# A change to a kernel

A Trainium2 kernel in raw Bass. Each change is traced through the code before it is run; then its result is given, and at the end why.

## The inputs

From the reference program:

~~~python
kernel_name = 'mk_cond_seq_d4_seqx_r2_28f49e'
~~~

The reference program's inputs, by name, type and shape:

~~~text
x: float32 [8, 512, 512]
cond_2048: float32 [8, 1024]
cond_1024: float32 [8, 512]
mask_BxS_ik0: int32 [8, 512]
mask_BxSx1_fk1: float32 [8, 512, 1]
mask_BxS_ff1: float32 [8, 512]
L0_cond_norm_scale: float32 [512]
L0_cond_norm_bias: float32 [512]
L0_cond_Wq: float32 [512, 512]
L0_cond_bq: float32 [512]
L0_cond_Wk: float32 [512, 512]
L0_cond_bk: float32 [512]
L0_cond_Wv: float32 [512, 512]
L0_cond_bv: float32 [512]
L0_cond_film_emb_W: float32 [1024, 1024]
L0_cond_film_emb_b: float32 [1024]
L0_cond_film_norm_scale: float32 [512]
L0_cond_film_norm_bias: float32 [512]
L0_cond_film_out_W: float32 [512, 512]
L0_cond_film_out_b: float32 [512]
L1_cond_ln_w: float32 [512]
L1_cond_ln_b: float32 [512]
L1_cond_Wq: float32 [512, 512]
L1_cond_bq: float32 [512]
L1_cond_Wk: float32 [512, 512]
L1_cond_bk: float32 [512]
L1_cond_Wv: float32 [512, 512]
L1_cond_bv: float32 [512]
L1_cond_W_emb: float32 [1024, 1024]
L1_cond_b_emb: float32 [1024]
L1_cond_ln2_w: float32 [512]
L1_cond_ln2_b: float32 [512]
L1_cond_W_out: float32 [512, 512]
L1_cond_b_out: float32 [512]
L2_cond_norm_w: float32 [512]
L2_cond_norm_b: float32 [512]
L2_cond_q_w: float32 [512, 512]
L2_cond_q_b: float32 [512]
L2_cond_k_w: float32 [512, 512]
L2_cond_k_b: float32 [512]
L2_cond_v_w: float32 [512, 512]
L2_cond_v_b: float32 [512]
L2_cond_emb_w: float32 [1024, 1024]
L2_cond_emb_b: float32 [1024]
L2_cond_sb_norm_w: float32 [512]
L2_cond_sb_norm_b: float32 [512]
L2_cond_out_w: float32 [512, 512]
L2_cond_out_b: float32 [512]
L3_cond_norm1_g: float32 [512]
L3_cond_norm1_b: float32 [512]
L3_cond_norm2_g: float32 [512]
L3_cond_norm2_b: float32 [512]
L3_cond_Wx: float32 [1024, 512]
L3_cond_bx: float32 [1024]
L3_cond_Wz: float32 [1024, 512]
L3_cond_bz: float32 [1024]
L3_cond_Wf: float32 [512, 1024]
L3_cond_bf: float32 [512]
L3_cond_Wada: float32 [1536, 1024]
L3_cond_bada: float32 [1536]
L3_cond_Wc1: float32 [1024, 1024]
L3_cond_bc1: float32 [1024]
L3_cond_Wc2: float32 [1024, 1024]
L3_cond_bc2: float32 [1024]
L3_cond_Wdbc1: float32 [96, 1024]
L3_cond_Wdt1: float32 [1024, 64]
L3_cond_bdt1: float32 [1024]
L3_cond_Alog1: float32 [1024, 16]
L3_cond_Dp1: float32 [1024]
L3_cond_Wdbc2: float32 [96, 1024]
L3_cond_Wdt2: float32 [1024, 64]
L3_cond_bdt2: float32 [1024]
L3_cond_Alog2: float32 [1024, 16]
L3_cond_Dp2: float32 [1024]
~~~

## The kernel

This version passes the check below. Parts that the changes do not touch are left out, as marked.

~~~python
import concourse.bass as bass
from concourse import mybir
from contextlib import ExitStack
F32 = mybir.dt.float32
I32 = mybir.dt.int32
ALU = mybir.AluOpType
ACT = mybir.ActivationFunctionType
AX = mybir.AxisListType
P = 128
B = 8
T = 512
D = 512
E = 1024
N = 16
R = 64
TT = T // P
DT = D // P
# ... lines 18 to 21 left out
NW, NB, BQ, BK, FS, FH, N2W, N2B = range(8)
# ... lines 23 to 25 left out
        self.plan, self.first, self.by, self.per = plan, {}, [], {}
        for name, n, engine in plan:
            self.first[name] = len(self.by)
            self.by += [engine] * n
        for engine in set(self.by):
# ... lines 31 to 35 left out
        at = self.first[name] + k
        engine = self.by[at]
        return engine, (b + 1) * self.per[engine] + self.by[: at + 1].count(engine)
    def before(self, b, name, k, ring):
        at = self.first[name] + k - ring
# ... lines 41 to 43 left out
        engine = self.by[at + self.n]
        return engine, b * self.per[engine] + self.by[: at + self.n + 1].count(engine)
def absent(stages, eng, semaphore, by, b, first, n=1):
    plan = stages.plan
    at = [i[0] for i in plan].index(first)
    count = lambda part: sum(k for _, k, engine in part if by in ("pe", engine))
    if not count(plan[at:at + n]):
        return
    before = (b + 1) * count(plan) + count(plan[:at])
# ... lines 53 to 65 left out
def prologue(nc, sems, d, mod_all, banks, ahead):
    PIECES, LAG = 9, 5
    with ExitStack() as ctx:
        sb = lambda n, s, t=F32: ctx.enter_context(nc.sbuf_tensor("pro_" + n, s, t))
        sem = lambda n: sems.take("pro_" + n)
        ident, x, xn, w_qk = ahead["ident"], ahead["x"], ahead["xn"], ahead["w"][0:2]
# ... lines 72 to 86 left out
        rows = [sb(f"rows{i}", [P, 512]) for i in range(2)]
# ... lines 88 to 110 left out
        with nc.Block() as block:
# ... lines 112 to 168 left out
            def _(pe):
# ... lines 170 to 206 left out
                def bias(s, h):
# ... lines 208 to 265 left out
            def _(dve):
# ... lines 267 to 276 left out
                col = lambda l, v: cols[:, l, v * DT:(v + 1) * DT].unsqueeze(2).broadcast_to([P, DT, B])
                def modulation(i):
# ... lines 279 to 286 left out
                    gain, shift = mod_all["gain"][:, l, :, :], mod_all["shift"][:, l, :, :]
# ... lines 288 to 344 left out
def attention_layer(nc, sems, d, mod_all, banks, layer, x_in, x_out, ahead):
    H = (16, 8, 16)[layer]
    dh = D // H
# ... lines 348 to 358 left out
        return banks[(4 if name in ("V", "YT", "K", "Q") else 0) + k]
    pre = f"l{layer}_"
    HG = 4
    NG = H // HG
    UNITS = TT * H
    with ExitStack() as ctx:
        sb = lambda n, s, t=F32: ctx.enter_context(nc.sbuf_tensor(pre + n, s, t))
        sem = lambda n: sems.take(pre + n)
        w, ident, xn = ahead["w"], ahead["ident"], ahead["xn"]
        cols = sb("cols", [P, 8 * DT])
        rows = sb("rows", [P, 3, D])
# ... lines 370 to 377 left out
        xn_t = sb("xn_t", [P, DT, T])
        k_t = sb("k_t", [P, DT, T])
        v_tm = sb("v_tm", [P, TT, D])
        q_t = sb("q_t", [P, DT, T])
# ... lines 382 to 391 left out
        if linear:
# ... lines 393 to 395 left out
            h_t = sb("h_t", [P, DT, T])
            attn = sb("attn", [P, DT, P])
        else:
            prob = sb("prob", [P, 2 * HG, T])
            prob_t = sb("prob_t", [P, 2, HG, TT, T])
            y_t = sb("y_t", [P, DT, T])
            y, h_t = prob[:, 0:TT, :], prob[:, TT:2 * TT, :]
# ... lines 403 to 421 left out
        pt_full, pt_ready, pv_done, y_drained = sem("pt_full"), sem("pt_ready"), sem("pv_done"), sem("y_drained")
        x_turned, x_moved, k_turned, k_moved = sem("x_turned"), sem("x_moved"), sem("k_turned"), sem("k_moved")
        xn_t_ready = sem("xn_t_ready")
        def wait_bank(pe, b, name, k):
            if linear:
                engine, count = st.before(b, name, k, 8)
# ... lines 428 to 438 left out
        def wait_drained(b, name, k):
            engine, count = st.drained(b, name, k)
            return drained[engine], count
# ... lines 442 to 504 left out
        def attention_act(act, b):
            def exps(g):
                for i in range(HG):
                    u = g * HG + i
                    act.wait_ge(s_drained, b * UNITS + u + 1)
                    h = (g // TT) * HG + i
                    act.activation(prob[:, u % (2 * HG), :], prob[:, u % (2 * HG), :], ACT.Exp, scale=-1.0,
                                   bias=s_max[:, u:u + 1],
                                   accum_out=q_sum[:, g % TT, h:h + 1]).then_inc(p_ready, 1)
# ... lines 514 to 553 left out
        with nc.Block() as block:
# ... lines 555 to 666 left out
            def _(act):
                act.wait_ge(cols_loaded, 16)
                col = lambda v, k: cols[:, v * DT + k:v * DT + k + 1]
# ... lines 670 to 677 left out
                def next_norms(b):
# ... lines 679 to 681 left out
                    for k in range(DT):
                        act.activation(xn_t[:, k, :].rearrange("p (t i r) -> p t i r", t=TT, i=4),
                                       xn[:, k, :].rearrange("p (i t r) -> p t i r", t=TT, i=4), ACT.Identity,
                                       scale=col(NW, k), bias=col(NB, k)).then_inc(xn_t_ready, 1)
                def next_k(b):
                    for k in range(DT):
                        drain(b, "K", k, k_t[:, k, :], ACT.Identity, bias=col(BK, k))
                def next_q(b):
                    for k in range(DT):
                        drain(b, "Q", k, q_t[:, k, :], ACT.Identity, bias=col(BQ, k))
# ... lines 692 to 699 left out
                def body(b, pair, j, last):
                    if linear:
# ... lines 702 to 705 left out
                        for k in range(DT):
                            drain(b, "TQ", k, q_t[:, k, :], ACT.Copy)
# ... lines 708 to 713 left out
                    for k in range(DT):
                        drain(b, "TY", k, h_t[:, k, :], ACT.Silu,
                              scale=mod_all["gain"][:, layer, k, bass.ds(b, 1)],
                              bias=mod_all["shift"][:, layer, k, bass.ds(b, 1)])
# ... lines 718 to 798 left out
            def _(dve):
# ... lines 800 to 805 left out
                col = lambda v, k: cols[:, v * DT + k:v * DT + k + 1]
                def norm_stats(b, src, out, agg, stats_sem, agg_sem):
                    for t in range(TT):
                        dve.bn_stats(out[:, t, :], src[:, t, :]).then_inc(stats_sem, 1)
# ... lines 810 to 941 left out
def softmax_layer(nc, sems, d, mod_all, banks, x_in, x_out, ahead):
    layer, H = 2, 16
    dh = D // H
    HG = 4
    GROUPS = (H // HG) * TT
# ... lines 947 to 953 stand in the diff
        around = [("YT", b - 1), ("T", b + 1), ("K", b + 1), ("Q", b + 1), ("TY", b - 1), ("V", b + 1), ("O", b - 1)]
        mine = [(name, c, k) for name, c in around for k in range(4)]
        for i, part in enumerate(mine):
            if 0 <= part[1] < B:
                at = 2 + i * 2 * (GROUPS - 1) // len(mine)
                slots.setdefault((b * GROUPS + at // 2, at % 2), []).append(part)
                order.append(part)
    order += [(name, B - 1, k) for name in ("YT", "TY", "O") for k in range(4)]
    silu_at = {}
    for (step, h), parts in slots.items():
        for name, b, k in parts:
            if name == "TY" and k == 3:
                silu_at[step + h, 1 - h] = b
# ... lines 967 to 972 stand in the diff
    with ExitStack() as ctx:
        sb = lambda n, s: ctx.enter_context(nc.sbuf_tensor("l2_" + n, s, F32))
        sem = lambda n: sems.take("l2_" + n)
        two = range(2)
        w, ident, x, xn, xs = ahead["w"], ahead["ident"], ahead["x"], ahead["xn"], ahead["xs"]
        cols = sb("cols", [P, 8 * DT])
        rows = sb("rows", [P, 2, D])
# ... lines 980 to 983 left out
        mask_add = [sb(f"mask_add{j}", [P, T]) for j in two]
        out, x_stored = ahead["out"], ahead["x_stored"]
        xn_t = sb("xn_t", [P, DT, T])
        k_t = [sb(f"k_t{j}", [P, DT, T]) for j in two]
        q_t = [sb(f"q_t{j}", [P, DT, T]) for j in two]
        v_tm = [sb(f"v_tm{j}", [P, TT, D]) for j in two]
        prob, prob_b = sb("prob", [P, 2 * HP, T]), sb("prob_b", [P, 2 * HP, T])
        prob_t = sb("prob_t", [P, PT_RING, HP, TT * P])
        prob_bt = sb("prob_bt", [P, PB_RING, 4, HP, P])
        y_t = sb("y_t", [P, DT, T])
        y, h_t = ahead["w_mod"][0][:, 0:TT, :], ahead["w_mod"][0][:, TT:ET, :]
        s_max, s_max_b = sb("s_max", [P, 2 * HP]), sb("s_max_b", [P, 2 * HP])
        q_sum = [sb(f"q_sum{j}", [P, TT, H]) for j in two]
# ... lines 997 to 1005 left out
        xs_normed, xs_scaled, xs_ready = sem("xs_normed"), sem("xs_scaled"), sem("xs_ready")
        stored_ahead = layer * B // 2 * 16 + 16
        f_full, drained = sem("f_full"), {"act": sem("f_act"), "dve": sem("f_dve")}
        s_full, s_drained, p_ready, pt_full = sem("s_full"), sem("s_drained"), sem("p_ready"), sem("pt_full")
        sb_full, sb_drained, pb_ready, pb_turned = sem("sb_full"), sem("sb_drained"), sem("pb_ready"), sem("pb_turned")
        pt_ready, pb_stored, pb_loaded, res_loaded = sem("pt_ready"), sem("pb_stored"), sem("pb_loaded"), sem("res_loaded")
        pv_done, y_drained = sem("pv_done"), sem("y_drained")
        mask_ready, stats_ready, mv_ready, var_ready = sem("mask_ready"), sem("stats"), sem("mv"), sem("var")
        rstd_ready, xn_ready, xb_ready, v_ready = sem("rstd"), sem("xn"), sem("xb"), sem("v_ready")
        y_stats_ready, y_mv_ready, y_var_ready = sem("y_stats"), sem("y_mv"), sem("y_var")
        y_rstd_ready, yn_ready, q_sum_ready, out_ready = sem("y_rstd"), sem("yn"), sem("q_sum"), sem("out_ready")
        silu_ready = sem("silu_ready")
        def blocks_of(step):
            home = xs if step < (B - 1) * GROUPS else w[0]
            half = home[:, step % 2 * 2:step % 2 * 2 + 2, :].rearrange("p a n -> p (a n)")
            return half.rearrange("p (j u n) -> p j u n", j=4, u=HP)
        def wait_drained(eng, name, b, k):
            engine, count = drained_count(place[name, b, k])
            eng.wait_ge(drained[engine], count)
        with nc.Block() as block:
            @block.sync
            def _(sp):
                sp.dma_start(cols[:, :], d["att_cols"][:, layer, :]).then_inc(cols_loaded, 16)
# ... lines 1029 to 1031 left out
                sp.dma_start(w[2][:, :, :], d["att_w"][layer, 2].rearrange("(k p) n -> p k n", p=P)
                             ).then_inc(w_ready[2], 16)
                sp.dma_start(rows[:, :, :].rearrange("p r n -> p (r n)"),
                             d["att_rows"][layer:layer + 1, D:3 * D].broadcast_to([P, 2 * D])).then_inc(const_loaded, 16)
# ... lines 1036 to 1040 left out
                def load_residual(b):
                    sp.dma_start(out[b % 2][:, :, :], x_in[b].rearrange("(t p) n -> p t n", p=P)).then_inc(res_loaded, 16)
                def store(b):
                    sp.wait_ge(out_ready, (b + 1) * TT)
# ... lines 1045 to 1055 stand in the diff
                    for j in range(4):
                        sp.dma_start(prob_bt[j * 32:(j + 1) * 32, step % PB_RING, :, :, :].rearrange("c i u n -> c i (u n)"),
                                     moved[:, j * 256:(j + 1) * 256].rearrange("(i c) x -> c i x", i=4)
                                     ).then_inc(pb_loaded, 16)
                load_mask(0)
                for j in range(2):
                    sp.wait_ge(x_stored[j], stored_ahead)
                load(1)
                load_residual(0)
                sp.dma_start(w[3][:, :, :], d["att_w"][layer, 3].rearrange("(k p) n -> p k n", p=P)
                             ).then_inc(w_ready[3], 16)
                load_residual(1)
                for step in range(LEAD):
                    move(step)
                for step in range(STEPS):
# ... lines 1071 to 1076 stand in the diff
                    if g == 1 and b >= 2:
                        store(b - 2)
                    if g == 2 and b + 2 < B:
# ... lines 1080 to 1095 left out
            def _(pool):
# ... lines 1097 to 1106 left out
                def biased(b):
                    pool.wait_ge(res_loaded, (b + 1) * 16)
# ... lines 1109 to 1127 left out
            def _(act):
                act.wait_ge(cols_loaded, 16)
                col = lambda v, k: cols[:, v * DT + k:v * DT + k + 1]
                def drain(name, b, k):
                    if ENGINE[name] != "act":
# ... lines 1133 to 1143 stand in the diff
                    act.activation(h_t[:, :, :], h_t[:, :, :], ACT.Silu).then_inc(silu_ready, DT)
                def exps(step, i):
                    at, b, g = step % 2 * HP + i, step // GROUPS, step % GROUPS
                    h = (g // TT) * HG + i
                    act.wait_ge(s_drained, step * HP + i + 1)
                    act.activation(prob[:, at, :], prob[:, at, :], ACT.Exp, scale=-1.0, bias=s_max[:, at:at + 1],
                                   accum_out=q_sum[b % 2][:, g % TT, h:h + 1]).then_inc(p_ready, 1)
                def exps_b(step, i):
                    at, b, g = step % 2 * HP + i, step // GROUPS, step % GROUPS
                    h = (g // TT) * HG + HP + i
                    act.wait_ge(sb_drained, step * HP + i + 1)
                    act.activation(prob_b[:, at, :], prob_b[:, at, :], ACT.Exp, scale=-1.0, bias=s_max_b[:, at:at + 1],
                                   accum_out=q_sum[b % 2][:, g % TT, h:h + 1]).then_inc(pb_ready, 1)
                def turned(step, i):
# ... lines 1158 to 1164 stand in the diff
                    exps_b(step, 0)
                    exps_b(step, 1)
                exps(0, 0)
                exps(0, 1)
                exps_b(LEAD, 0)
                exps_b(LEAD, 1)
                for step in range(STEPS):
# ... lines 1172 to 1184 stand in the diff
                    for part in slots.get((step, 1), []):
                        drain(*part)
                    if (step, 1) in silu_at:
                        silu(silu_at[step, 1])
                for k in range(4):
                    wait_drained(act, "TY", B - 1, k)
                    act.activation(h_t[:, k, :], h_t[:, k, :], ACT.Silu).then_inc(silu_ready, 1)
            @block.tensor
# ... lines 1193 to 1223 stand in the diff
                        if name == "O" and k == 0:
                            pe.wait_ge(silu_ready, DT * (b + 1))
# ... lines 1226 to 1232 stand in the diff
                    b, g = step // GROUPS, step % GROUPS
                    quad, t = g // TT, g % TT
                    if g == 0 and i % HP == 0:
                        wait_drained(pe, "K", b, DT - 1)
                        wait_drained(pe, "Q", b, DT - 1)
                    if step > 0:
                        pe.wait_ge(drained_of, (step - 1) * HP + i % HP + 1)
                    head = slice(dh * i, dh * (i + 1))
                    pe.matmul(banks_of[i % HP], q_t[b % 2][head, quad, t * P:(t + 1) * P], k_t[b % 2][head, quad, :],
                              start=True, stop=True).then_inc(full_of, 1)
                def scores_a(step):
                    for i in range(HP):
                        scores(step, i, s_banks[0:2], s_full, s_drained)
                def scores_b(step):
                    for i in range(HP, HG):
# ... lines 1248 to 1257 stand in the diff
                    b, g = step // GROUPS, step % GROUPS
                    quad, t = g // TT, g % TT
                    if g == 0:
                        pe.wait_ge(v_ready, (b + 1) * TT)
                    pe.wait_ge(pt_ready, HP * (step + 1))
                    pe.wait_ge(pb_loaded, 64 * (step + 1))
                    if t == 0 and step >= TT:
                        pe.wait_ge(y_drained, step // TT)
                    for m in range(TT):
                        for i in range(HG):
                            h = quad * HG + i
                            turned_p = (prob_t[:, step % PT_RING, i, m * P:(m + 1) * P] if i < HP else
                                        prob_bt[:, step % PB_RING, :, i - HP, m * 32:(m + 1) * 32])
                            last = pe.matmul(v_bank[dh * i:dh * (i + 1), t * P:(t + 1) * P],
                                             v_tm[b % 2][:, m, h * dh:(h + 1) * dh], turned_p,
                                             start=(m == 0), stop=(m == TT - 1))
                    last.then_inc(pv_done, 1)
                for part in order[:start - 4]:
                    filler(*part)
                scores_b(0)
                for part in order[start - 4:start - 2]:
                    filler(*part)
                scores_b(1)
                for part in order[start - 2:start]:
                    filler(*part)
                scores_b(2)
                scores_a(0)
                scores_b(LEAD)
                for step in range(STEPS):
                    if step + 1 < STEPS:
                        scores_a(step + 1)
# ... lines 1289 to 1300 stand in the diff
                        filler(name, B - 1, k)
            @block.vector
            def _(dve):
# ... lines 1304 to 1318 left out
                def normed(b):
                    dve.wait_ge(rstd_ready, b + 1)
                    if b >= 1:
                        dve.wait_ge(f_full, full("T", b - 1, DT - 1))
                    for t in range(TT):
                        dve.tensor_scalar(xn[:, t, :], x[:, t, :], mv[:, t, 0:1], rstd[:, t:t + 1],
                                          ALU.subtract, ALU.mult).then_inc(xn_ready, 1)
                def front_normed():
                    dve.wait_ge(pb_stored, 16 * (B - 1) * GROUPS)
                    dve.wait_ge(rstd_ready, B + 1)
                    for t in range(TT):
                        dve.tensor_scalar(xs[:, t, :], x[:, t, :], mv[:, t, 0:1], rstd[:, t:t + 1],
                                          ALU.subtract, ALU.mult).then_inc(xs_normed, 1)
                def front_scaled():
                    dve.wait_ge(ada_loaded, 16)
# ... lines 1334 to 1366 left out
                def inverse_sums(b):
                    dve.wait_ge(p_ready, (b + 1) * GROUPS * HP)
                    dve.wait_ge(pb_ready, (b + 1) * GROUPS * HP)
                    dve.reciprocal(q_sum[b % 2][:, :, :], q_sum[b % 2][:, :, :]).then_inc(q_sum_ready, 1)
                def drain(name, b, k):
                    if ENGINE[name] != "dve":
                        return
                    dve.wait_ge(f_full, full(name, b, k))
# ... lines 1375 to 1396 stand in the diff
                def maxima(step, i):
                    at, b = step % 2 * HP + i, step // GROUPS
                    dve.wait_ge(s_full, step * HP + i + 1)
                    if step >= 2:
                        dve.wait_ge(pt_full, (step - 2) * HP + i + 1)
                    dve.tensor_tensor_reduce(out=prob[:, at, :], in0=s_banks[i], in1=mask_add[b % 2][:, :],
                                             op0=ALU.add, op1=ALU.min, scale=-1.0, scalar=3.0e38,
                                             accum_out=s_max[:, at:at + 1]).then_inc(s_drained, 1)
                def maxima_b(step, i):
                    at, b = step % 2 * HP + i, step // GROUPS
                    dve.wait_ge(sb_full, step * HP + i + 1)
                    if step >= 2:
                        dve.wait_ge(pb_turned, (step - 2) * HP + i + 1)
                    if step % GROUPS == 0 and i == 0:
                        dve.wait_ge(mask_ready, b + 1)
                    dve.tensor_tensor_reduce(out=prob_b[:, at, :], in0=s_banks[HP + i], in1=mask_add[b % 2][:, :],
                                             op0=ALU.add, op1=ALU.min, scale=-1.0, scalar=3.0e38,
                                             accum_out=s_max_b[:, at:at + 1]).then_inc(sb_drained, 1)
                def turn_b(step, i):
                    dve.wait_ge(pb_ready, step * HP + i + 1)
                    if step >= 2:
                        dve.wait_ge(pb_stored, 16 * (step - 1))
                    if step == (B - 1) * GROUPS:
                        dve.wait_ge(f_full, full("Q", B - 1, DT - 1))
                    dve.transpose(blocks_of(step)[:, :, i, :].rearrange("p j (k r) -> p k j r", r=32),
                                  prob_b[:, step % 2 * HP + i, :]).then_inc(pb_turned, 1)
                def y_copy(quad):
                    dve.wait_ge(pv_done, (quad + 1) * TT)
                    if quad >= TT:
                        dve.wait_ge(f_full, full("YT", quad // TT - 1, TT - 1))
                    dve.tensor_copy(y_t[:, quad % DT, :], v_bank).then_inc(y_drained, 1)
                mask(0)
                for step in range(LEAD):
# ... lines 1430 to 1434 left out
                    for part in order[start - 4 + 2 * step:start - 2 + 2 * step] if step < 2 else ():
                        drain(*part)
# ... lines 1437 to 1442 left out
                for step in range(STEPS):
# ... lines 1444 to 1458 left out
                    for part in slots.get((step, 0), []):
                        drain(*part)
# ... lines 1461 to 1483 left out
                    for part in slots.get((step, 1), []):
                        drain(*part)
# ... lines 1486 to 1495 left out
def front_layer(nc, sems, d, mod_all, banks, x_in, ahead):
    with ExitStack() as ctx:
        sb = lambda n, s: ctx.enter_context(nc.sbuf_tensor("fr_" + n, s, F32))
        sem = lambda n: sems.take("fr_" + n)
        two = range(2)
        ident = ahead["ident"]
# ... lines 1502 to 1511 left out
        xn = [ahead["xn"], sb("xn1", [P, TT, D])]
        resid = sb("resid", [P, TT, D])
        turned = sb("turned", [P, 4, DT, TT, 32])
        xn_t = [sb(f"xn_t{j}", [P, DT, T]) for j in two]
# ... lines 1516 to 1529 left out
        x_loaded, ada_loaded = [sem(f"x_loaded{j}") for j in two], [sem(f"ada_loaded{j}") for j in two]
        stats_ready, mv_ready, var_ready, rstd_ready = sem("stats"), sem("mv"), sem("var"), sem("rstd")
        stats2_ready, mv2_ready, var2_ready, rstd2_ready = sem("stats2"), sem("mv2"), sem("var2"), sem("rstd2")
        norm_ready, scale_ready, xs_ready, xn_ready = sem("norm"), sem("scale"), sem("xs"), sem("xn")
# ... lines 1534 to 1540 left out
        with nc.Block() as block:
            @block.sync
            def _(sp):
# ... lines 1544 to 1550 left out
                for s in range(2):
                    sp.dma_start(w_dlt[:, :, s, :], fused[:, s, :, 0:R]).then_inc(w_dbc_loaded, 16)
                for s in range(2):
                    sp.dma_start(w_bc[:, :, s, :], fused[:, s, :, R:R + 2 * N]).then_inc(w_dbc_loaded, 16)
# ... lines 1555 to 1565 left out
                for b in range(B):
                    if b == B - 1:
# ... lines 1568 to 1571 left out
                        for i in range(2):
                            sp.dma_start(scan["dlt"][0][i * R:(i + 1) * R, :], d["dlt_d"][0, 0]).then_inc(scan["dlt_loaded"], 16)
# ... lines 1574 to 1576 left out
                        sp.dma_start(scan["xn_t"].rearrange("p k n -> p (k n)"), d["xn_d"][0]).then_inc(scan["xn_loaded"], 16)
# ... lines 1578 to 1589 left out
                    if b >= 1:
                        sp.wait_ge(c_ready, b)
                        sp.dma_start(d["c_d"][b - 1].rearrange("s n t -> (s n) t"), c_t[:, :]).then_inc(c_stored, 16)
                    sp.wait_ge(dlt_drained, b + 1)
                    sp.dma_start(d["dlt_d"][b].rearrange("s r t -> (s r) t"), dlt[:, :]).then_inc(dlt_stored, 16)
# ... lines 1595 to 1598 left out
                    for h in range(parts):
                        if h == 3:
                            sp.wait_ge(c_ready, B)
                            sp.dma_start(d["c_d"][B - 1].rearrange("s n t -> (s n) t"), c_t[:, :]).then_inc(c_stored, 16)
# ... lines 1603 to 1612 left out
            def _(pool):
# ... lines 1614 to 1620 left out
                def residual(b):
                    rows = lambda row: row.unsqueeze(1).broadcast_to([P, TT, D])
# ... lines 1623 to 1645 left out
            def _(act):
# ... lines 1647 to 1654 left out
                def c_rows(b):
# ... lines 1656 to 1658 left out
                    act.activation(c_t[:, :], banks[3][0:2 * N, :], ACT.Copy).then_inc(c_ready, 1)
                def scaled(b):
# ... lines 1661 to 1663 left out
                    for k in range(DT):
                        act.activation(xn_t[b % 2][:, k, :].rearrange("p (t i r) -> p t i r", t=TT, i=4),
                                       xn[b % 2][:, k, :].rearrange("p (i t r) -> p t i r", t=TT, i=4), ACT.Identity,
                                       scale=cols[:, G2 + k:G2 + k + 1], bias=cols[:, B2 + k:B2 + k + 1]
                                       ).then_inc(t_drained, 1)
                for k in range(DT):
                    act.wait_ge(t_full, k + 1)
                    act.activation(xn_t[0][:, k, :], banks[k % 2], ACT.Identity, scale=cols[:, G2 + k:G2 + k + 1],
                                   bias=cols[:, B2 + k:B2 + k + 1]).then_inc(t_drained, 1)
# ... lines 1673 to 1805 left out
def scan_layer(nc, sems, d, mod_all, wide, x_out, first):
# ... lines 1807 to 1813 left out
    with ExitStack() as ctx:
        sb = lambda n, s: ctx.enter_context(nc.sbuf_tensor("sc_" + n, s, F32))
        sem = lambda n: sems.take("sc_" + n)
        two = range(2)
        ident, half, wdt, neg_a = (first[n] for n in ("ident", "half", "wdt", "neg_a"))
# ... lines 1819 to 1823 left out
        xn_t, w_z, dlt = first["xn_t"], first["w_z"], first["dlt"]
# ... lines 1825 to 1859 left out
        with nc.Block() as block:
# ... lines 1861 to 1997 left out
            def _(act):
# ... lines 1999 to 2001 left out
                def softplus(slot):
# ... lines 2003 to 2010 left out
                    act.activation(soft[:, :], soft[:, :], ACT.Exp, scale=-1.0, bias=cap[:, :]).then_inc(soft_ready, 1)
                def softplus_end(slot):
                    act.wait_ge(soft_ready, 3 * slot + 2)
                    act.activation(soft[:, :], soft[:, :], ACT.Ln, bias=1.0).then_inc(soft_ready, 1)
                def direct(slot):
                    b, s, m = where(slot)
                    if s == 0:
# ... lines 2018 to 2020 left out
                        act.activation(y_sum[b % 2][:, m, :], z_bank, ACT.Identity, scale=cols[:, DPC + m:DPC + m + 1],
                                       bias=dp_bias[:, m:m + 1]).then_inc(z_direct, 1)
# ... lines 2023 to 2028 left out
                def exchange(slot):
                    act.wait_ge(decay_ready, 16 * slot + 2)
                    for g in range(2):
                        act.activation(delta_x[g * 64:(g + 1) * 64, :], delta[slot % 2][(1 - g) * 64:(2 - g) * 64, :],
                                       ACT.Copy).then_inc(exchanged, 1)
                    act.wait_ge(exchanged, 2 * (slot + 1))
                def half_output(piece):
# ... lines 2036 to 2038 left out
                    act.activation(o_part[:, :], z_bank[:, 0:256], ACT.Copy).then_inc(o_halved, 1)
# ... lines 2040 to 2045 left out
                act.activation(flat, flat, ACT.Copy, scale=-1.0).then_inc(const_ready, 1)
# ... lines 2047 to 2051 left out
                for chunk in range(CHUNKS + AHEAD):
# ... lines 2053 to 2062 left out
                    if chunk < CHUNKS:
# ... lines 2064 to 2070 left out
                        for i in range(2):
# ... lines 2072 to 2075 left out
                            act.activation(decay[step % DECAYS][:, :], of[:, :], ACT.Exp,
                                           scale=neg_a[:, s, m, n:n + 1]).then_inc(decay_ready, 1)
# ... lines 2078 to 2082 left out
            def _(pe):
                pe.wait_ge(const_loaded, 3 * 16)
                def dt_product(slot):
# ... lines 2086 to 2091 left out
                    for g in range(2):
                        half_of = slice(g * 64, (g + 1) * 64)
                        pe.matmul(s_bank[half_of, :], wdt[i * R:(i + 1) * R, s, m // 2, half_of],
                                  dlt[r % 2][i * R:(i + 1) * R, :], start=True, stop=True).then_inc(dl_full, 1)
                def z_product(slot, ks):
                    b, s, m = where(slot)
                    if 0 in ks:
# ... lines 2099 to 2104 left out
                        part = slot - 18
                        if part >= 0 and part % 2 == 0:
                            pe.wait_ge(o_halved, part // 2 + 1)
                        if part >= 0 and part % 2 == 1:
                            pe.wait_ge(o_drained, part // 2 + 1)
# ... lines 2110 to 2118 left out
                def inputs(chunk):
# ... lines 2120 to 2127 left out
                    for k in range(4):
                        for i in range(2):
                            rows = slice(i * 64, (i + 1) * 64)
# ... lines 2131 to 2138 left out
                def sums(quad, h):
# ... lines 2140 to 2144 left out
                    for i in range(2):
                        n = 2 * i + h
                        for g in range(2):
                            to = (g + i) % 2
                            ins = pe.matmul(acc[i][to * 64:(to + 1) * 64, :], half[g * 64:(g + 1) * 64, :],
                                            state[quad % STATES][g * 64:(g + 1) * 64, n, :],
                                            start=(q == 0 and h == 0), stop=(q == 3 and h == 1))
                            if h == 1:
                                ins.then_inc(summed, 1)
# ... lines 2154 to 2283 left out
def program(nc, d, out):
    with ExitStack() as ctx:
        wide = [ctx.enter_context(nc.psum_tensor(f"wide{i}", [P, 1024], F32)) for i in range(4)]
        banks = [wide[i // 2][:, (i % 2) * 512:(i % 2 + 1) * 512] for i in range(8)]
        sb = lambda n, s: ctx.enter_context(nc.sbuf_tensor(n, s, F32))
        mod_all = {"gain": sb("gain", [P, 3, DT, B]), "shift": sb("shift", [P, 3, DT, B]),
                   "ssm_cols": sb("ssm_cols", [P, 72]), "bzc": sb("bzc", [P, 16])}
        d = dict(d)
# ... lines 2292 to 2298 stand in the diff
            @block.sync
            def _(sp):
                sp.dma_start(mod_all["ssm_cols"][:, :], d["ssm_cols"]).then_inc(cols_loaded, 16)
# ... lines 2302 to 2306 left out
        first = {"ident": sb("ident", [P, P]), "half": sb("half", [P, 64]), "wdt": sb("wdt", [P, 2, ET // 2, P]),
                 "neg_a": sb("neg_a", [P, 2, ET, N]), "b_tm": sb("b_tm0", [P, 4, N]), "xn_t": set_0[:, 0:DT, :],
# ... lines 2309 to 2311 left out
        with ExitStack() as shared:
# ... lines 2313 to 2317 left out
            prologue(nc, sems, d, mod_all, banks, ahead)
# ... lines 2319 to 2322 left out
            attention_layer(nc, sems, d, mod_all, banks, 0, d["x"], d["x1"], ahead)
            sems.clear()
            attention_layer(nc, sems, d, mod_all, banks, 1, d["x1"], d["x2"], ahead)
            sems.clear()
            softmax_layer(nc, sems, d, mod_all, banks, d["x2"], d["x3"], ahead)
            sems.clear()
            front_layer(nc, sems, d, mod_all, banks, d["x3"], ahead)
            sems.clear()
        scan_layer(nc, sems, d, mod_all, wide, out, first)
def kernel(**inputs):
# ... lines 2333 to 2336 left out
    col = lambda a: a.reshape(-1, P).T
# ... lines 2338 to 2396 left out
~~~

## The check

Each version is built for the chip and then run in the instruction-level simulator with its race detector on. The run must end, and the outputs must be finite and agree with the reference within bounds. A version can fail by a data race, a semaphore race, a deadlock, NaN or inf, wrong values, a read of memory that it has not written, or a refusal by the build. The simulator fills memory that was never written with NaN and refuses most reads of bytes that still belong to an earlier tile. The race detector takes semaphore waits and drains, with what follows from them, as order. Queue order serves between TensorE's matmuls and transposes, except in the row-tile case below; on another engine it does not order a compute instruction's write after an earlier compute instruction's read, whatever the distance. It also counts as data races, when nothing orders them, two engines on one PSUM bank and 32-partition quadrant, reads included; two matmuls from different row tiles of one tiling mode into one bank and quadrant; and two Pool instructions in which different Q7 cores both read or both write the same 16 partitions, the cores being counted from each operand's start partition. A wait on an engine's compute instruction covers its earlier compute instructions. Most reads of SBUF or PSUM bytes last written under another tensor's name are refused, padding included.

## Change 1, to the kernel above

~~~diff
--- before.py
+++ after.py
@@ -947,7 +947,7 @@
     STEPS = B * GROUPS
     PT_RING, PB_RING, LEAD, HP = 2, 3, 3, HG // 2
     ENGINE = {"YT": "dve", "T": "act", "K": "act", "TY": "dve", "Q": "act", "O": "dve", "V": "dve"}
-    s_banks, t_banks, v_bank, f_bank = banks[0:4], banks[4:6], banks[6], banks[7]
+    s_banks, t_bank, v_bank, f_banks = banks[0:4], banks[4], banks[5], banks[6:8]
     order = [(name, 0, k) for name in ("T", "K", "Q", "V") for k in range(4)]
     start, slots = len(order), {}
     for b in range(B):
@@ -967,6 +967,8 @@
     place = {part: i for i, part in enumerate(order)}
     def full(name, b, k):
         return place[name, b, k] + 1
+    def f_bank(name, b, k):
+        return f_banks[place[name, b, k] % 2]
     def drained_count(at):
         engine = ENGINE[order[at][0]]
         return engine, sum(ENGINE[p[0]] == engine for p in order[:at + 1])
@@ -1045,11 +1047,15 @@
                     sp.dma_start(x_out[b].rearrange("(t p) n -> p t n", p=P), out[b % 2][:, :, :]
                                  ).then_inc(x_stored[b % 2], 16)
                 def move(step):
-                    blocks, moved = blocks_of(step), d["p_d"][step % 2]
                     sp.wait_ge(pb_turned, HP * (step + 1))
-                    if step >= 2:
-                        sp.wait_ge(pb_loaded, 64 * (step - 1))
-                    sp.dma_start(moved, blocks.rearrange("p j u n -> p (j u n)")).then_inc(pb_stored, 16)
+                    if step >= 3:
+                        sp.wait_ge(pb_loaded, 64 * (step - 2))
+                    sp.dma_start(d["p_d"][step % 3], blocks_of(step).rearrange("p j u n -> p (j u n)")
+                                 ).then_inc(pb_stored, 16)
+                    if step >= 1:
+                        move_back(step - 1)
+                def move_back(step):
+                    moved = d["p_d"][step % 3]
                     sp.wait_ge(pb_stored, 16 * (step + 1))
                     if step >= PB_RING:
                         sp.wait_ge(pv_done, step - PB_RING + 1)
@@ -1071,6 +1077,8 @@
                     b, g = step // GROUPS, step % GROUPS
                     if step + LEAD < STEPS:
                         move(step + LEAD)
+                    if step + LEAD == STEPS:
+                        move_back(STEPS - 1)
                     if g == 0 and b + 1 < B:
                         sp.wait_ge(mask_ready, b + 1)
                         load_mask(b + 1)
@@ -1133,11 +1141,11 @@
                         return
                     act.wait_ge(f_full, full(name, b, k))
                     if name == "T":
-                        ins = act.activation(xn_t[:, k, :], f_bank, ACT.Identity, scale=col(NW, k), bias=col(NB, k))
+                        ins = act.activation(xn_t[:, k, :], f_bank(name, b, k), ACT.Identity, scale=col(NW, k), bias=col(NB, k))
                     elif name == "K":
-                        ins = act.activation(k_t[b % 2][:, k, :], f_bank, ACT.Identity, bias=col(BK, k))
+                        ins = act.activation(k_t[b % 2][:, k, :], f_bank(name, b, k), ACT.Identity, bias=col(BK, k))
                     else:
-                        ins = act.activation(q_t[b % 2][:, k, :], f_bank, ACT.Identity, bias=col(BQ, k))
+                        ins = act.activation(q_t[b % 2][:, k, :], f_bank(name, b, k), ACT.Identity, bias=col(BQ, k))
                     ins.then_inc(drained["act"], 1)
                 def silu(b):
                     wait_drained(act, "TY", b, DT - 1)
@@ -1158,7 +1166,7 @@
                     act.wait_ge(pt_full, step * HP + i + 1)
                     if step >= PT_RING:
                         act.wait_ge(pv_done, step - PT_RING + 1)
-                    act.activation(prob_t[:, step % PT_RING, i, :], t_banks[i], ACT.Copy).then_inc(pt_ready, 1)
+                    act.activation(prob_t[:, step % PT_RING, i, :], t_bank, ACT.Copy).then_inc(pt_ready, 1)
                 for part in order[:start]:
                     drain(*part)
                 for step in range(LEAD):
@@ -1172,13 +1180,13 @@
                     if step + 1 < STEPS:
                         exps(step + 1, 0)
                     turned(step, 0)
-                    if step + 1 < STEPS:
-                        exps(step + 1, 1)
                     for part in slots.get((step, 0), []):
                         drain(*part)
                     if (step, 0) in silu_at:
                         silu(silu_at[step, 0])
                     turned(step, 1)
+                    if step + 1 < STEPS:
+                        exps(step + 1, 1)
                     if step + 1 + LEAD < STEPS:
                         exps_b(step + 1 + LEAD, 0)
                         exps_b(step + 1 + LEAD, 1)
@@ -1193,31 +1201,32 @@
             def _(pe):
                 wq, wk, wv, wo = w
                 def filler(name, b, k):
-                    at = place[name, b, k]
-                    if at >= 1:
-                        engine, count = drained_count(at - 1)
+                    at, bank = place[name, b, k], f_bank(name, b, k)
+                    if at >= 2:
+                        engine, count = drained_count(at - 2)
                         pe.wait_ge(drained[engine], count)
                     if name == "YT":
                         if k == 0:
                             pe.wait_ge(y_drained, (b + 1) * DT)
                         for i in range(4):
-                            last = pe.transpose(f_bank[:, i * P:(i + 1) * P], y_t[:, i, k * P:(k + 1) * P], ident[:, :])
+                            last = pe.transpose(bank[:, i * P:(i + 1) * P], y_t[:, i, k * P:(k + 1) * P], ident[:, :])
                     elif name == "T":
                         if k == 0:
                             pe.wait_ge(xn_ready, (b + 1) * TT)
                         for i in range(4):
-                            last = pe.transpose(f_bank[:, i * P:(i + 1) * P], xn[:, i, k * P:(k + 1) * P], ident[:, :])
+                            last = pe.transpose(bank[:, i * P:(i + 1) * P], xn[:, i, k * P:(k + 1) * P], ident[:, :])
                     elif name == "TY":
                         if k == 0:
                             pe.wait_ge(yn_ready, (b + 1) * TT)
                         for i in range(4):
-                            last = pe.transpose(f_bank[:, i * P:(i + 1) * P], y[:, i, k * P:(k + 1) * P], ident[:, :])
+                            last = pe.transpose(bank[:, i * P:(i + 1) * P], y[:, i, k * P:(k + 1) * P], ident[:, :])
                     elif name in ("K", "Q"):
                         weight = wk if name == "K" else wq
+                        wait_drained(pe, "T", b, DT - 1)
                         if b == 0:
                             pe.wait_ge(w_ready[1 if name == "K" else 0], 16)
                         for i in range(DT):
-                            last = pe.matmul(f_bank, weight[:, i, k * P:(k + 1) * P], xn_t[:, i, :],
+                            last = pe.matmul(bank, weight[:, i, k * P:(k + 1) * P], xn_t[:, i, :],
                                              start=(i == 0), stop=(i == DT - 1))
                     else:
                         src, weight = (xn_t, wv) if name == "V" else (h_t, wo)
@@ -1226,7 +1235,7 @@
                         if b == 0:
                             pe.wait_ge(w_ready[2 if name == "V" else 3], 16)
                         for i in range(DT):
-                            last = pe.matmul(f_bank, src[:, i, k * P:(k + 1) * P], weight[:, i, :],
+                            last = pe.matmul(bank, src[:, i, k * P:(k + 1) * P], weight[:, i, :],
                                              start=(i == 0), stop=(i == DT - 1))
                     last.then_inc(f_full, 1)
                 def scores(step, i, banks_of, full_of, drained_of):
@@ -1248,10 +1257,10 @@
                         scores(step, i, s_banks[2:4], sb_full, sb_drained)
                 def turn(step, i):
                     pe.wait_ge(p_ready, step * HP + i + 1)
-                    if step >= 1:
-                        pe.wait_ge(pt_ready, (step - 1) * HP + i + 1)
+                    if step * HP + i >= 1:
+                        pe.wait_ge(pt_ready, step * HP + i)
                     for m in range(TT):
-                        last = pe.transpose(t_banks[i][:, m * P:(m + 1) * P],
+                        last = pe.transpose(t_bank[:, m * P:(m + 1) * P],
                                             prob[:, step % 2 * HP + i, m * P:(m + 1) * P], ident[:, :])
                     last.then_inc(pt_full, 1)
                 def values(step):
@@ -1289,12 +1298,13 @@
                     if step + 1 + LEAD < STEPS:
                         scores_b(step + 1 + LEAD)
                     turn(step, 0)
+                    for part in slots.get((step, 0), []):
+                        filler(*part)
                     turn(step, 1)
                     if step >= 1:
                         values(step - 1)
-                    for h in range(2):
-                        for part in slots.get((step, h), []):
-                            filler(*part)
+                    for part in slots.get((step, 1), []):
+                        filler(*part)
                 values(STEPS - 1)
                 for name in ("YT", "TY", "O"):
                     for k in range(4):
@@ -1375,22 +1385,22 @@
                     if name == "YT":
                         dve.wait_ge(q_sum_ready, b + 1)
                         dve.tensor_tensor(y[:, k, :].rearrange("p (h e) -> p h e", e=dh),
-                                          f_bank.rearrange("p (h e) -> p h e", e=dh),
+                                          f_bank(name, b, k).rearrange("p (h e) -> p h e", e=dh),
                                           q_sum[b % 2][:, k, :].unsqueeze(2).broadcast_to([P, H, dh]), ALU.mult
                                           ).then_inc(drained["dve"], 1)
                     elif name == "V":
-                        dve.tensor_tensor(v_tm[b % 2][:, k, :], f_bank, rows[:, 0, :], ALU.add
+                        dve.tensor_tensor(v_tm[b % 2][:, k, :], f_bank(name, b, k), rows[:, 0, :], ALU.add
                                           ).then_inc(drained["dve"], 1)
                         wait_drained(dve, "V", b, k)
                         dve.tensor_scalar(v_tm[b % 2][:, k, :], v_tm[b % 2][:, k, :],
                                           keep[:, b * TT + k:b * TT + k + 1], None, ALU.mult).then_inc(v_ready, 1)
                     elif name == "TY":
-                        dve.tensor_scalar(h_t[:, k, :], f_bank, mod_all["gain"][:, layer, k, b:b + 1],
+                        dve.tensor_scalar(h_t[:, k, :], f_bank(name, b, k), mod_all["gain"][:, layer, k, b:b + 1],
                                           mod_all["shift"][:, layer, k, b:b + 1], ALU.mult, ALU.add
                                           ).then_inc(drained["dve"], 1)
                     else:
                         dve.wait_ge(xb_ready, b + 1)
-                        dve.tensor_tensor(out[b % 2][:, k, :], f_bank, out[b % 2][:, k, :], ALU.add
+                        dve.tensor_tensor(out[b % 2][:, k, :], f_bank(name, b, k), out[b % 2][:, k, :], ALU.add
                                           ).then_inc(drained["dve"], 1)
                         wait_drained(dve, "O", b, k)
                         dve.sem_inc(out_ready, 1)
@@ -2292,7 +2302,7 @@
         for name, shape in (("wz_tiles", [2 * ET, P, D]), ("wdbc_d", [P, 2 * DT * 96]), ("dbc_bias_d", [1, 192]),
                             ("ada_d", [B, 3 * D]), ("x1", [B, T, D]), ("x2", [B, T, D]), ("x3", [B, T, D]),
                             ("resid_d", [B, T, D]), ("xn_d", [B, P, DT * T]), ("mx_d", [B, ET, P, T]),
-                            ("p_d", [2, P, 1024]), ("dlt_d", [B, 2, R, T]), ("c_d", [B, 2, N, T]), ("b_d", [B, T, 2 * N])):
+                            ("p_d", [3, P, 1024]), ("dlt_d", [B, 2, R, T]), ("c_d", [B, 2, N, T]), ("b_d", [B, T, 2 * N])):
             d[name] = nc.dram_tensor(name, shape, F32, kind="Internal").ap()
         cols_loaded = ctx.enter_context(nc.semaphore("cols_loaded"))
         with nc.Block() as block:
~~~

### Trace

**Step 1. Hunks in order.**
1. `t_banks` (4, 5) becomes `t_bank` (4); `v_bank` moves from 6 to 5; `f_banks` is 6 and 7.
2. New `f_bank(name, b, k)` picks by `place % 2`.
3. SP `move` is split: store(step) to `p_d[step % 3]`, then `move_back(step - 1)`; semaphores `pb_stored`, `pb_loaded`, `pv_done`.
4. `move_back(STEPS - 1)` runs when `step + LEAD == STEPS`.
5. ACT drains read `f_bank(...)`.
6. `turned` reads `t_bank`.
7. ACT: `exps(step + 1, 1)` moves behind the half-0 drains and `turned(step, 1)`.
8. PE fillers wait on `at - 2`; K and Q gain a wait on T; matmuls use `bank`.
9. `turn` waits for `pt_ready >= step * HP + i`.
10. PE half-0 fillers go between the two turns.
11. DVE drains read `f_bank(...)`.
12. `p_d` grows to three slots.

**Step 2. Bank map.** Scores hold 0-3, transposes 4, values 5, fillers 6 and 7: eight banks, each with one role. Each piece is `[P, 512]` fp32, one 2 KiB bank. All printed uses have the new call form.

**Step 3. Filler ring.** Place 0 uses bank 6, place 1 bank 7, place 2 bank 6 after `drained_count(0)`. Place 16 waits for the drain of place 14. The last place also waits for its same-parity predecessor. Can ACT and DVE meet in one bank? Place n+2 is written only after n is drained, and its reader waits for `full`, so two live drains use different banks. `drained` counts one engine's drains, and each engine walks `order`. The ring is sound.

**Step 4. What the old `at - 1` wait also covered.** K0 reads all four slices of `xn_t`; `at - 2` reaches only T2. The line `wait_drained(pe, "T", b, DT - 1)` supplies T3. V comes later on PE, so it inherits that wait. Scores wait for K3 and Q3 themselves. TY waits for `yn_ready`, O for `silu_ready`, YT for `y_drained`, values for `v_ready`. For overwriting `xn_t`, ACT waits on T's `f_full`, which is later on PE than the previous V. For `h_t`, TY's `f_full` follows the earlier O products. For `y`, YT follows the earlier TY. Apart from T3, which the added line now covers, none of these rested on `at - 1` alone.

**Step 5. One transpose bank.** turn(0,0) does not wait. turn(0,1) waits for `pt_ready` 1, which is turned(0,0); turn(1,0) waits for 2; turn(127,1) waits for 255. ACT waits for `pt_full` step*2+i+1. Write and read alternate exactly in bank 4. `prob_t` keeps its `pv_done` wait.

**Step 6. Can the new order close a cycle?** GROUPS is 16 and `mine` has 28 parts, so `at = 2 + i*30//28` gives distinct slots. In step s, PE issues scores_a(s+1), scores_b(s+4), turn(s,0), half-0 filler, turn(s,1), values(s-1), half-1 filler. ACT does exps(s+1,0), turned(s,0), half-0 drain, turned(s,1), exps(s+1,1), exps_b(s+4), half-1 drain. turn(s,1) needs turned(s,0), which precedes the ACT drain; that drain needs the half-0 filler, which precedes turn(s,1). It also needs exps(s,1), from ACT step s-1. No cycle between these two.

Middle trip: T3 sits at (4,1), K0 at (5,0). The K0 filler needs ACT's drain at the end of step 4, whose inputs are PE step 4 work. YT0 for batch b-1 sits at local step 1, half 0, and needs `y_drained` 4b, from values(16b-1), issued in PE step 16b. TY3 is at (11,0), its silu at (11,1), O0 at (13,1), so that order holds.

The DVE body around those points is left out. `maxima(s+1)` needs PE work already issued in step s. SP's `move(step + LEAD)` and the preloaded `exps_b(LEAD)` suggest turn_b(s+3) in step s, fed by ACT step s-1. A hidden reversal cannot be excluded, but no printed line shows one.

**Step 7. The moved exps.** exps(s+1,1) comes later on ACT; its consumer is turn(s+1,1) in the next PE step. `maxima` two steps later waits for `pt_full`, which follows through `p_ready`, so `prob` and `s_max` stay protected. The last `exps(127,1)` is issued in step 126.

**Step 8. DRAM ring.** store(3) reuses slot 0 after `pb_loaded` 64, the four loads of step 0. store(4) waits for 128, store(127) for 8000, the loads through step 124. Those loads were issued in move(125). The slots agree with `[3, P, 1024]`. move_back(3) waits for `pv_done` 1. The last, move_back(127), runs at SP step 125 and waits for `pv_done` 125, from PE step 125. values(124) needs loads issued at SP step 122. SP does not lock. `prob_bt` stays a ring of three under the same `pv_done` rule.

**Step 9. `pb_stored` with two stores in flight.** store(1) is issued before `move_back(0)` waits for 16, and nothing makes store(0) complete first. The Trainium skill, on the DMA page, warns that two DMAs in flight on one semaphore can fill a count with the later one's engine increments. On silicon this is a real weakness. The same holds for `turn_b`, which waits for 16*(step-1), and for `front_normed` at 1792.

Does the check call this a race? The passing kernel supplies evidence about the detector: `load_residual(0)` and `load_residual(1)` both raise `res_loaded` from SP with no wait on the first load, while pool waits for 16. Likewise the old `move(step + 1)` issued loads with those of `step` possibly in flight, while PE waited for `pb_loaded` 64*(step+1). Both were accepted on one issuing queue with one semaphore. The new stores share exactly that shape, all from SP. Accepted there, the count stands for the earlier DMA; the risk remains open in principle.

**Step 10. Source buffers of the stores.** turn_b(step) overwrites half `step % 2` after `pb_stored` 16*(step-1), so store(step-2) is in. At step 112 the home becomes `w[0]`, guarded by Q(7,3)'s `f_full`; `front_normed` waits for all 112 `xs` stores. These counts did not change meaning.

**Step 11. Start and tail.** PE issues T, K, Q, then scores_b(0), V0-V1, scores_b(1), V2-V3. DVE drains V in matching pairs. The tail YT, TY, O follows the same ring, and ACT raises `silu_ready` to 32 before O0 passes.

**Step 12. Weighing.** Bank ring, transposes, DRAM ring and final trip close on printed waits. The riskiest access is the load from `p_d[step % 3]` beside the next store; `sp.wait_ge(pb_stored, 16 * (step + 1))` closes it, given how the check evidently counts DMAs of one queue. A semaphore race there ranks first among possible failures, then a hidden DVE cycle. The forecast is a pass.

Verdict before the run: it passes the check (chance of passing: 77 in 100).

### Result

The version failed with a semaphore race.

~~~text
SemaphoreRace: SP (I-5995) increments semaphore 133:l2_pb_stored from 16 to 32 and is not ordered after DVE (I-15508)'s wait for it >= 16, which can be met by SP (I-5993) (incremented it to 16) and also by this update: on hardware the wait may pass after either.
~~~

## Trying a fix

Step 9 found it, then dismissed it: I-5993 and I-5995 are stores 0 and 1, and the DVE wait for 16 is likely `turn_b(2, 0)`. Stores need ordering before issue; `pb_loaded` and `res_loaded` get the same order. SP waits keep all consumer counts valid.

~~~diff
--- before.py
+++ after.py
@@ -1042,4 +1042,6 @@
                     sp.dma_start(mask_in[:, :], d["mask2"][b].broadcast_to([P, T])).then_inc(mask_loaded, 16)
                 def load_residual(b):
+                    if b >= 1:
+                        sp.wait_ge(res_loaded, 16 * b)
                     sp.dma_start(out[b % 2][:, :, :], x_in[b].rearrange("(t p) n -> p t n", p=P)).then_inc(res_loaded, 16)
                 def store(b):
@@ -1051,4 +1053,6 @@
                     if step >= 3:
                         sp.wait_ge(pb_loaded, 64 * (step - 2))
+                    if step >= 1:
+                        sp.wait_ge(pb_stored, 16 * step)
                     sp.dma_start(d["p_d"][step % 3], blocks_of(step).rearrange("p j u n -> p (j u n)")
                                  ).then_inc(pb_stored, 16)
@@ -1058,4 +1062,6 @@
                     moved = d["p_d"][step % 3]
                     sp.wait_ge(pb_stored, 16 * (step + 1))
+                    if step >= 1:
+                        sp.wait_ge(pb_loaded, 64 * step)
                     if step >= PB_RING:
                         sp.wait_ge(pv_done, step - PB_RING + 1)
~~~

Each store is now issued after the previous store's full count, so its increment follows those any `pb_stored` wait counted. Loads of consecutive steps and residual loads gain the same order. Every new SP wait names a DMA already issued, so none should deadlock. The deferred load-back and three `p_d` slots remain. A fault hidden behind this early one, likely in left-out DVE order, is the main risk; a pass is more likely. Chance of passing: 83 in 100.

The patched version passed the check.

The pass confirms that ordering the stores ends the reported race; no chip ran the patched version. The patch cures the fault and keeps the deferred load-back and three `p_d` slots. It gives up the overlap of neighbouring stores, of load groups of neighbouring steps and of residual loads. The `pb_loaded` and `res_loaded` hunks were not tested alone. Placing the wait in `turn_b(2, 0)` guessed at left-out calls.

## Why change 1 failed

An uncounted increment is safe when ordered after the wait or after the increments it counted; store 1's is ordered after neither. Before the change, `move(0)` waited for `pb_stored` 16 before `move(1)` could issue store 1. On a chip the engine increments of both stores could make up the count early: DVE could overwrite blocks still being read, and `move_back(0)` could load unfinished `p_d` data. That damage was not run.

The trace in hindsight. Step 9 found the place and the hazard but dismissed it: "The new stores share exactly that shape, all from SP." That comparison was false for the loads. The old `move(step + 1)` stored and waited for `pb_stored` between two groups of loads; the new `move(1)` has only the wait for `pb_turned` between store 0 and store 1. The `res_loaded` comparison does lack a printed wait between its two loads, and no run explains why that was accepted; it was still no proof for another pair.

Step 10 then claimed "so store(step-2) is in" and "These counts did not change meaning". The counts stayed while their meaning changed, because a later store could now contribute. Step 8 made the same mistake with "store(3) reuses slot 0 after `pb_loaded` 64, the four loads of step 0": the loads of step 1, issued in `move(2)` with no printed wait that covers those of step 0, can contribute to that 64. The message does not report this, but the patched version makes `move_back` wait for `pb_loaded` 64 * step before it issues its loads.

Step 12 leaned on `sp.wait_ge(pb_stored, 16 * (step + 1))`, which for step 0 runs after store 1 has been issued and cannot separate the two.

To carry over. When a change moves a DMA's completion wait behind the issue of the next DMA on the same semaphore, recheck every consumer that waits for the earlier count. The wait still holds where the later increment is ordered after it or after the increments that it counted; otherwise an unchanged threshold by itself is no proof of the earlier DMA.
